# A change to a kernel

A Trainium2 kernel in raw Bass. Each change is traced through the code before it is run; then its result is given, and at the end why.

## The inputs

From the reference program:

~~~python
kernel_name = 'mk_decoder_preln_d2_seqx_r4_6cd10b'
~~~

The reference program's inputs, by name, type and shape:

~~~text
x: float32 [32, 112, 256]
ctx_1024: float32 [32, 375, 256]
mask_1x1xSxS2_if1: int32 [1, 1, 112, 375]
mask_BxS2_bf1: bool [32, 375]
L0_attn_W_in: float32 [256, 1024]
L0_attn_dw_kernel: float32 [4, 512]
L0_attn_pw_kernel: float32 [512, 512]
L0_attn_conv_bias: float32 [512]
L0_attn_W_x: float32 [512, 32]
L0_attn_W_dt: float32 [16, 512]
L0_attn_b_dt: float32 [512]
L0_attn_A_log: float32 [512, 8]
L0_attn_D: float32 [512]
L0_attn_W_out: float32 [512, 256]
L0_xattn_wq: float32 [256, 256]
L0_xattn_bq: float32 [256]
L0_xattn_wk: float32 [256, 256]
L0_xattn_bk: float32 [256]
L0_xattn_wv: float32 [256, 256]
L0_xattn_bv: float32 [256]
L0_xattn_wo: float32 [256, 256]
L0_xattn_bo: float32 [256]
L0_ffn_Wg: float32 [256, 8]
L0_ffn_We: float32 [256, 256]
L0_ffn_be: float32 [256]
L1_attn_w_qkv: float32 [768, 256]
L1_attn_w_conv1: float32 [256]
L1_xattn_Wq: float32 [256, 256]
L1_xattn_Wk: float32 [256, 256]
L1_xattn_Wv: float32 [256, 256]
L1_xattn_Wo: float32 [256, 256]
L1_xattn_bo: float32 [256]
L1_ffn_q_w: float32 [256, 256]
L1_ffn_q_b: float32 [256]
L1_ffn_k_w: float32 [256, 128]
L1_ffn_k_b: float32 [128]
L1_ffn_v_w: float32 [256, 128]
L1_ffn_v_b: float32 [128]
L1_ffn_o_w: float32 [256, 256]
L1_ffn_o_b: float32 [256]
L1_ffn_router_w: float32 [256, 8]
L1_ffn_router_b: float32 [8]
L1_ffn_w1: float32 [8, 256, 512]
L1_ffn_b1: float32 [8, 512]
L1_ffn_w2: float32 [8, 512, 256]
L1_ffn_b2: float32 [8, 256]
~~~

## The kernel

This version passes the check below. Parts that the changes do not touch are left out, as marked.

~~~python
from contextlib import ExitStack
import math
import numpy as np
import concourse.bass as bass
from concourse import mybir
F32 = mybir.dt.float32
BF16 = mybir.dt.bfloat16
I32 = mybir.dt.int32
ALU = mybir.AluOpType
ACT = mybir.ActivationFunctionType
AX_X = mybir.AxisListType.X
B, S, D = 32, 112, 256
SK = 375
KC, KP = 3, 125
DC = D // 128
H, DK = 16, 16
# ... lines 17 to 34 left out
def reuse(eng, sem, count):
    if not (isinstance(count, int) and count <= 0):
        eng.wait_ge(sem, count)
# ... lines 38 to 73 left out
    E, G = 8, 4
# ... lines 75 to 113 left out
class KeysAndValues:
    def __init__(self, nc, name, ctx_t, weights):
        self.ctx_t, self.weights = ctx_t, weights
        self.keys = nc.dram_tensor(name + "keys_rows", (B, 128, DC, SK), F32).ap()
        self.values = nc.dram_tensor(name + "values_rows", (B, KP, KC, H, DK + 1), F32).ap()
class MambaWeights:
    def __init__(self, scope, w):
        DI, N, IC, LOW = 512, 8, 4, 32
# ... lines 122 to 137 left out
def load_and_fold(nc, keep, x_in, name, w, w_eff, mamba_w, later):
    DI, TAPS = 512, 4
# ... lines 140 to 142 left out
    with ExitStack() as stack:
# ... lines 144 to 148 left out
        bank = [psum(f"bank{n}", [128, 512]) for n in range(2 * TAPS)]
# ... lines 150 to 182 left out
        def _(pe):
            pe.wait_ge(loaded, 48)
            for tap in range(TAPS):
                pe.wait_ge(scaled_ready, tap + 1)
                for m in range(DC):
                    for c in range(IC):
                        last = pe.matmul(bank[2 * tap + m][:, 0:DI], scaled[:, tap, c, m * 128:(m + 1) * 128], pw[:, c, :],
# ... lines 190 to 192 left out
        def _(act):
            for tap in range(TAPS):
                for m in range(DC):
                    act.wait_ge(folded, DC * tap + m + 1)
                    act.activation(w_eff[:, tap, m, :], bank[2 * tap + m][:, 0:DI], ACT.Copy)
# ... lines 198 to 206 left out
def mamba_groups(nc, keep, name, mamba_w, w_eff, ahead):
    G = 4
    GROUPS = B // G
    T = G * S
    DI, N, R, TAPS = 512, 8, 16, 4
# ... lines 212 to 216 left out
    GATES, TURN, CONV, OUT_A, DELTAS, OUT_B, FRONTS = 0, 4, 6, 10, 11, 15, 16
    with ExitStack() as stack:
# ... lines 219 to 228 left out
        context, keys_out, values_out = sb("context", [128, 2, DC, SK]), sb("keys_out", [128, DC, SK]), sb("values_out", [KP, KC, H, DK + 1])
# ... lines 230 to 263 left out
        def used(g, u):
            if not isinstance(g, int):
# ... lines 266 to 355 left out
        def _(pe):
# ... lines 357 to 359 left out
            def turn_rows(g):
                pe.wait_ge(normed_ready, G * (g + 2))
                for c in range(DC):
                    bank = front(g, TURN + c)
                    for b in range(G):
                        last = pe.transpose(bank[:, b * S:(b + 1) * S], normed[:, b, c * 128:(c + 1) * 128], keep.ident[0:S, 0:S])
                    last.then_inc(front_done[(TURN + c) % 2], 1)
            def gate(g, chunks):
                for m in chunks:
                    bank = front(g, GATES + m)
                    for c in range(DC):
                        last = pe.matmul(by_batch(bank[:, 0:T]), w_gate[:, c, m * 128:(m + 1) * 128], normed_t[:, c, :, PAD:],
                                         start=c == 0, stop=c == DC - 1)
                    last.then_inc(front_done[(GATES + m) % 2], 1)
            def convolve(g, m):
# ... lines 375 to 377 left out
                bank = front(g, CONV + m)
                for tap in range(TAPS):
                    for c in range(DC):
                        last = pe.matmul(by_batch(bank[:, 0:T]), w_eff[:, tap, c, m * 128:(m + 1) * 128], normed_t[:, c, :, tap:tap + S],
# ... lines 382 to 390 left out
            def deltas(g):
                pe.wait_ge(low_read, g + 2)
                for m in range(IC):
                    band = slice(LOW * m, LOW * (m + 1))
                    bank = front(g, DELTAS + m)
                    pe.matmul(bank[:, 0:T], w_dt[band, :], low[band, :],
                              start=True, stop=True).then_inc(front_done[(DELTAS + m) % 2], 1)
            def project_out(g, k, half):
                u = OUT_B if half else OUT_A
                pe.wait_ge(gated, g)
                bank = front(g, u)
                for r in range(2):
                    b = 2 * half + r
                    for c in range(IC):
                        last = pe.matmul(bank[0:S, r * D:(r + 1) * D], y[:, k, c, b * S:(b + 1) * S], w_out[:, c, :],
                                         start=c == 0, stop=c == IC - 1)
                last.then_inc(front_done[u % 2], 1)
            def keys_and_values(g, r):
# ... lines 409 to 416 left out
                for part, chunks in ((2, (0, 1)), (3, (2,))):
                    reuse(pe, kv_read, KV_PARTS * (t - 1) + part + 1)
                    for j, kc in enumerate(chunks):
                        for c in range(DC):
                            last = pe.matmul(kv_bank[part][0:KP, j * D:(j + 1) * D], context[:, r % 2, c, kc * KP:(kc + 1) * KP], wv[:, c, :],
# ... lines 422 to 464 left out
        def _(act):
# ... lines 466 to 473 left out
            def read_rows(g):
                for c in range(DC):
                    act.activation(normed_t[:, c, :, PAD:], by_batch(front(g, TURN + c)[:, 0:T]), ACT.Copy).then_inc(front_read[(TURN + c) % 2], 1)
# ... lines 477 to 480 left out
            def skip(g, k):
                for c in range(IC):
                    last = act.activation(y[:, k, c, :], inner[:, c, :], ACT.Copy, scale=skip_w[:, c:c + 1])
# ... lines 484 to 488 left out
            def read_low(g):
                act.wait_ge(low_done, g + 2)
                reuse(act, low_stored, 16 * (g + 1))
                act.activation(low[:, :], low_bank[:, 0:T], ACT.Copy).then_inc(low_read, 1)
            def read_keys_and_values(t):
                bk = ahead.weights.bk
                for m in range(DC):
# ... lines 496 to 499 left out
                    else:
                        act.activation(keys_out[:, m, :], kv_bank[m][:, 0:SK], ACT.Copy).then_inc(kv_read, 1)
                act.wait_ge(kv_done, KV_PARTS * t + 3)
                reuse(act, values_stored, 16 * t)
                act.activation(values_out[:, 0:2, :, 0:DK], kv_bank[2][0:KP, 0:2 * D].rearrange("p (c h v) -> p c h v", c=2, h=H),
                               ACT.Copy).then_inc(kv_read, 1)
                act.wait_ge(kv_done, KV_PARTS * (t + 1))
                act.activation(values_out[:, 2, :, 0:DK], kv_bank[3][0:KP, 0:D].rearrange("p (h v) -> p h v", h=H),
                               ACT.Copy).then_inc(kv_read, 1)
            def softplus(g):
                reuse(act, decay_ready, N * (g + 1))
                for m in range(IC):
                    bank = front(g, DELTAS + m)
                    act.activation(delta[:, m, :], bank[:, 0:T], ACT.Relu, bias=b_dt[:, m:m + 1])
                    act.activation(soft[:, m, :], bank[:, 0:T], ACT.Abs, bias=b_dt[:, m:m + 1]).then_inc(front_read[(DELTAS + m) % 2], 1)
# ... lines 515 to 657 left out
def cross_attention(nc, keep, name, ctx_t, weights, mask, masked_t, key_mask, agent, later, stored):
    with ExitStack() as stack:
# ... lines 660 to 665 left out
        else:
            keys = [scope.sb(f"keys{n}", [128, DC, SK]) for n in range(2)]
            values = [scope.sb(f"values{n}", [KP, KC, H, DK + 1]) for n in range(2)]
# ... lines 669 to 671 left out
        if mask is not None:
            masks_raw = scope.sb("mask_raw", [S, SK], mybir.dt.int32), scope.sb("masked_raw", [KP, KC, S], mybir.dt.int32)
        else:
            masks_raw = scope.sb("mask_raw", [S, B, SK], mybir.dt.uint8), None
        def load_ahead(sp):
# ... lines 677 to 682 left out
            if mask is not None:
                sp.dma_start(masks_raw[0][:, :], mask).then_inc(masks_in, 16)
                sp.dma_start(masks_raw[1][:, :, :], masked_t.rearrange("(c p) s -> p c s", c=KC)).then_inc(masks_in, 16)
# ... lines 686 to 698 left out
def attention_queries(nc, keep, name, queries_t, weights, out_bias, load_ahead):
    G = 4
    GROUPS = B // G
    T = G * S
    with ExitStack() as stack:
# ... lines 704 to 710 left out
        turn_bank = [[psum(f"turn_bank{n}{c}", [128, 512]) for c in range(DC)] for n in range(2)]
# ... lines 712 to 715 left out
        normed_ready, turned, turned_read = sem("normed_ready"), sem("turned"), sem("turned_read")
# ... lines 717 to 731 left out
        def _(pe):
            def turn(i):
                n = i % 2
                reuse(pe, turned_read, DC * (i - 1))
                for c in range(DC):
                    for b in range(G):
                        pe.wait_ge(normed_ready, G * i + b + 1)
                        last = pe.transpose(turn_bank[n][c][:, b * S:(b + 1) * S], normed[n][:, b, c * 128:(c + 1) * 128],
                                            keep.ident[0:S, 0:S])
                    last.then_inc(turned, 1)
# ... lines 742 to 764 left out
        def _(act):
            def read_rows(i):
                n = i % 2
                reuse(act, queries_done[DC - 1], i - 1)
                for c in range(DC):
                    act.wait_ge(turned, DC * i + c + 1)
                    act.activation(normed_t[n][:, c, :], turn_bank[n][c][:, 0:T], ACT.Copy).then_inc(turned_read, 1)
            act.wait_ge(loaded, LOADED)
            act.wait_ge(bias_done, 1)
            act.activation(out_bias[:, :], bias_bank[0:S, 0:D], ACT.Copy).then_inc(bias_ready, 1)
            read_rows(0)
            for i in range(GROUPS):
# ... lines 777 to 782 left out
                else:
                    act.activation(out, query_bank[0][:, 0:T], ACT.Copy).then_inc(queries_read[0], 1)
        @block.vector
        def _(dve):
            def rows(i):
                n = i % 2
                reuse(dve, turned, DC * (i - 1))
# ... lines 790 to 804 left out
def agent_values_and_queries(nc, keep, name, queries_t, weights, out_bias, agent, load_ahead):
    G = 4
    GROUPS = B // G
    T = G * S
    with ExitStack() as stack:
# ... lines 810 to 817 left out
        turn_bank = [psum(f"turn_bank{c}", [128, 512]) for c in range(DC)]
# ... lines 819 to 823 left out
        normed_ready, turned, turned_read = sem("normed_ready"), sem("turned"), sem("turned_read")
# ... lines 825 to 843 left out
        def _(pe):
# ... lines 845 to 850 left out
            def turn(i):
                reuse(pe, turned_read, DC * i)
                for c in range(DC):
                    for b in range(G):
                        pe.wait_ge(normed_ready, G * i + b + 1)
                        last = pe.transpose(turn_bank[c][:, b * S:(b + 1) * S], normed[i % 2][:, b, c * 128:(c + 1) * 128], keep.ident[0:S, 0:S])
                    last.then_inc(turned, 1)
# ... lines 858 to 879 left out
        def _(act):
# ... lines 881 to 883 left out
            def normalise_rows(i):
                act.wait_ge(shift_ready, i + 1)
                reuse(act, turned, DC * (i - 1))
# ... lines 887 to 889 left out
            def read_rows(i):
                reuse(act, queries_done[DC - 1], i - 1)
                for c in range(DC):
                    act.wait_ge(turned, DC * i + c + 1)
                    act.activation(normed_t[i % 2][:, c, :], turn_bank[c][:, 0:T], ACT.Copy).then_inc(turned_read, 1)
            def read_queries(i):
                act.wait_ge(queries_done[0], i + 1)
                act.activation(queries_t[:, 0, here(i), :].rearrange("p b s -> p (b s)"), query_bank[0][:, 0:T], ACT.Copy).then_inc(queries_read[0], 1)
            act.wait_ge(bias_done, 1)
            act.activation(out_bias[:, :], query_bank[0][0:S, 0:D], ACT.Copy).then_inc(bias_ready, 1)
# ... lines 900 to 949 left out
def attention_heads(nc, keep, name, queries_t, heads_out, ctx_t, weights, source, stored, masks_raw, masks_in, replaced):
    NQ, G = 4, 4
    VW = DK + 1
    VP = 32
    T = G * S
    LAST = NQ * B
    projected = stored is None
    with ExitStack() as stack:
# ... lines 958 to 962 left out
        if projected:
            context, context_in = source
            keys = [sb(f"keys{n}", [128, DC, SK]) for n in range(2)]
            values = [sb(f"values{n}", [KP, KC, H, VP]) for n in range(2)]
# ... lines 967 to 972 left out
        probs = [sb(f"probs{n}", [S, G, SK]) for n in range(2)]
        probs_t = [sb(f"probs_t{n}", [KP, KC, T]) for n in range(2)]
        sums_t = sb("sums_t", [128, NQ * S])
        inverse = sb("inverse", [S, H])
        if replaced:
            masked = sb("masked", [S, SK])
            masked_on_keys = sb("masked_on_keys", [KP, KC, S])
            added = [sb("added", [S, SK])] * 2
            any_masked = sb("any_masked", [S, 1])
            masked_values = [sb(f"masked_values{n}", [S, H, VW]) for n in range(2)]
# ... lines 983 to 989 left out
        turn_bank = [psum(f"turn_bank{n}", [128, 512]) for n in range(2)]
        proj_bank = psum("proj_bank", [128, 512])
        sums_bank = psum("sums_bank", [128, 512])
        sums_psum = proj_bank[0:S, 0:H * VP].rearrange("p (h v) -> p h v", h=H)
        weights_in, constants, masks = weights.loaded, sem("constants"), sem("masks")
        key_row_ready, key_mask_started, key_mask_added = sem("key_row_ready"), sem("key_mask_started"), sem("key_mask_added")
        proj_done, proj_read, queries_ready = sem("proj_done"), sem("proj_read"), sem("queries_ready")
        scores_done, max_started, max_ready, negmax_ready, probs_ready = (
            sem(n) for n in ("scores_done", "max_started", "max_ready", "negmax_ready", "probs_ready"))
        turned, turned_by_dve, turned_by_act, weighed = (
            sem(n) for n in ("turned", "turned_by_dve", "turned_by_act", "weighed"))
# ... lines 1001 to 1003 left out
        PLACES = ["masked_values"] * replaced + ["keys0", "keys1", "values01"] * projected + ["sums"] + ["values2"] * projected
        def place(t, what):
            if isinstance(t, int) and t < 0:
                return ["keys0", "keys1", "values01", "values2"].index(what)
            if isinstance(t, int) and t == 0:
                return 4 * projected + [p for p in PLACES if p != "sums"].index(what)
            before = 4 * projected + len(PLACES) - 1
            if isinstance(t, int) and t >= B - 1:
                late = ["masked_values"] * replaced + ["sums"]
                at = late.index(what) if t == B - 1 else len(late)
                return before + len(PLACES) * (B - 2) + at
            return before + len(PLACES) * (t - 1) + PLACES.index(what)
        def live(t, c, lag):
            return not isinstance(t, int) or 0 <= NQ * t + c - lag < LAST
        def has(t):
            return not isinstance(t, int) or 0 <= t < B
# ... lines 1020 to 1029 left out
        def _(sp):
            def load_context(t, s):
                sp.wait_ge(proj_done, place(t - 3, "values2") + 1)
# ... lines 1033 to 1038 left out
            load = load_context if projected else load_keys_and_values
# ... lines 1040 to 1045 left out
        def _(pool):
# ... lines 1047 to 1059 left out
            def weigh_masked(t, s):
                pool.wait_ge(masked_exp_ready, t + 1)
                first = isinstance(t, int) and t == 0
                pool.wait_ge(proj_read, place(t, "masked_values" if first else "sums") + 1)
                pool.tensor_tensor(masked_part[:, :, :], masked_values[s][:, :, :],
                                   masked_exp[:, :].unsqueeze(2).broadcast_to([S, H, VW]), ALU.mult).then_inc(masked_part_ready, 1)
            def row_of(t, s):
                if has(t + 1):
                    if not replaced:
                        add_key_mask(t + 1, 1 - s)
                    spread_queries(t + 1, 1 - s)
                if replaced and has(t - 1):
                    weigh_masked(t - 1, 1 - s)
            pool.wait_ge(weights_in, N_WEIGHTS)
            pool.wait_ge(masks_in, 32 if replaced else 16)
            if replaced:
                pool.tensor_scalar(masked[:, :], mask_raw[:, :], 0.0, None, ALU.is_equal).then_inc(masks, 1)
                pool.tensor_scalar(masked_on_keys[:, :, :], masked_raw[:, :, :], 0.0, None, ALU.is_equal).then_inc(masks, 1)
                pool.wait_ge(masks, 1)
                pool.tensor_scalar(added[0][:, :], masked[:, :], -BIG, None, ALU.mult).then_inc(masks, 1)
            all_rows(pool, row_of)
        @block.tensor
        def _(pe):
            def project(t, s, what):
                reuse(pe, proj_read, place(t, what))
                if what == "masked_values":
                    if not projected:
                        pe.wait_ge(values_in[s], 8 * (t - s) + 16)
                    for kc in range(KC):
                        last = pe.matmul(proj_bank[0:S, 0:H * VW], masked_on_keys[:, kc, :], values[s][:, kc, :, 0:VW],
                                         start=kc == 0, stop=kc == KC - 1)
                elif what in ("keys0", "keys1"):
                    m = int(what == "keys1")
                    if m == 0:
                        pe.wait_ge(context_in[1 - s], 8 * (t + 1 - (1 - s)) + 16)
                    for c in range(DC):
                        last = pe.matmul(proj_bank[:, 0:SK], wk[:, c, m * 128:(m + 1) * 128], context[1 - s][:, c, :],
                                         start=c == 0, stop=c == DC - 1)
                elif what in ("values01", "values2"):
                    for j, kc in enumerate((0, 1) if what == "values01" else (2,)):
                        for c in range(DC):
                            last = pe.matmul(proj_bank[0:KP, j * D:(j + 1) * D], context[1 - s][:, c, kc * KP:(kc + 1) * KP],
                                             wv[:, c, :], start=c == 0, stop=c == DC - 1)
                else:
                    pe.wait_ge(sums_ready, t)
                    for c in range(NQ):
                        last = pe.transpose(proj_bank[0:S, c * 128:(c + 1) * 128], sums_t[:, c * S:(c + 1) * S], keep.ident[:, :])
                last.then_inc(proj_done, 1)
            def score(t, s, c):
                q = NQ * t + c
                if c == 0:
                    pe.wait_ge(queries_ready, t + 1)
                    if projected:
                        pe.wait_ge(proj_read, place(t - 1, "keys1") + 1)
                    else:
                        pe.wait_ge(keys_in[s], 8 * (t - s) + 16)
                reuse(pe, max_ready, G * q)
                m, j = c // 2, c % 2
                for g in range(G):
# ... lines 1119 to 1124 stand in the diff
                    reuse(pe, turned_by_act, q)
                elif kc == 1:
                    reuse(pe, turned_by_dve, 2 * q)
                else:
                    pe.wait_ge(turned_by_dve, 2 * q + 1)
                for g in range(G):
                    last = pe.transpose(turn_bank[(par + kc) % 2][0:KP, g * S:(g + 1) * S],
                                        probs[par][:, g, kc * KP:(kc + 1) * KP], keep.ident[0:S, 0:S])
                last.then_inc(turned, 1)
            def weigh(q, t, s, c):
                par = c % 2
                if c == 0:
                    reuse(pe, sums_ready, t)
                    if projected:
# ... lines 1139 to 1146 stand in the diff
                        last = pe.matmul(sums_bank[32 * g:32 * g + width, c * S:(c + 1) * S], values[s][:, kc, G * c + g, :],
                                         probs_t[par][:, kc, g * S:(g + 1) * S], start=kc == 0, stop=kc == KC - 1)
                last.then_inc(weighed, 1)
            def row_of(t, s):
                for c in range(NQ):
                    q = NQ * t + c
# ... lines 1153 to 1168 stand in the diff
                        score(forward, s if c < 3 else 1 - s, (c + 1) % NQ)
            pe.wait_ge(weights_in, N_WEIGHTS)
            pe.wait_ge(constants, 2)
            if replaced:
                pe.wait_ge(masks, 3)
            all_rows(pe, row_of)
        @block.vector
        def _(dve):
            def add_mask_and_max(q, t, s, par, g):
                if g == 0:
                    if not replaced:
                        dve.wait_ge(key_mask_added, t + 1)
                    dve.wait_ge(scores_done, q + 1)
                    reuse(dve, probs_ready, G * (q - 1))
                    dve.sem_inc(max_started, 1)
                dve.tensor_tensor_reduce(scores[par][:, g, :], score_bank[g][0:S, 0:SK], added[s][:, :], 1.0, -BIG,
                                         ALU.add, ALU.max, row_max[par][:, g:g + 1]).then_inc(max_ready, 1)
            def negate_max(q, t, s, c, par):
                dve.wait_ge(max_ready, G * (q + 1))
                if replaced and c == 0:
                    reuse(dve, masked_exp_ready, t - 1)
                dve.tensor_scalar(negmax[s][:, G * c:G * (c + 1)], row_max[par][:, :], floor[:, :], -1.0,
                                  ALU.max, ALU.mult).then_inc(negmax_ready, 1)
            def read_turned(q, par, kc):
# ... lines 1193 to 1199 stand in the diff
                    dve.wait_ge(masked_part_ready, t + 1)
                    dve.tensor_tensor(heads_sum[:, :, :], sums_psum[:, :, 0:VW], masked_part[:, :, :], ALU.add).then_inc(proj_read, 1)
                    dve.wait_ge(proj_read, place(row_t, "sums") + 1)
                    total = heads_sum
                else:
                    total = sums_psum
                dve.reciprocal(inverse[:, :], total[:, :, DK]).then_inc(inverse_ready, 1)
                dve.wait_ge(inverse_ready, t + 1)
                last = dve.tensor_tensor(heads_out[:, bass.ds(t, 1), :].rearrange("p o (h v) -> p (o h) v", h=H), total[:, :, 0:DK],
                                         inverse[:, :].unsqueeze(2).broadcast_to([S, H, DK]), ALU.mult)
                if not replaced:
                    last.then_inc(proj_read, 1)
            def row_of(t, s):
                for c in range(NQ):
                    q = NQ * t + c
                    par = c % 2
                    if live(t, c, 0):
                        add_mask_and_max(q, t, s, par, 0)
# ... lines 1218 to 1231 stand in the diff
            else:
                dve.memset(sums_bank[:, 0:NQ * S // 2], 0.0).then_inc(constants, 1)
                dve.memset(sums_bank[:, NQ * S // 2:NQ * S], 0.0).then_inc(constants, 1)
            if replaced:
                dve.wait_ge(masks, 3)
                dve.reduce_max(any_masked[:, :], masked[:, :], AX_X).then_inc(constants, 1)
                dve.wait_ge(constants, 3)
                dve.tensor_scalar(any_masked[:, :], any_masked[:, :], -1.0, BIG, ALU.add, ALU.mult).then_inc(constants, 1)
                dve.wait_ge(constants, 4)
                dve.tensor_scalar(floor[:, :], any_masked[:, :], -1e-9, None, ALU.add).then_inc(constants, 1)
            else:
                dve.memset(floor[:, :], -BIG).then_inc(constants, 1)
            dve.wait_ge(constants, 5 if replaced else 3)
            all_rows(dve, row_of)
        @block.scalar
        def _(act):
            def read_projection(t, s, what):
                act.wait_ge(proj_done, place(t, what) + 1)
                if what == "masked_values":
                    reuse(act, masked_part_ready, t - 1)
                    act.activation(masked_values[s][:, :, :].rearrange("p h v -> p (h v)"), proj_bank[0:S, 0:H * VW],
                                   ACT.Copy).then_inc(proj_read, 1)
                elif what in ("keys0", "keys1"):
                    m = int(what == "keys1")
                    reuse(act, scores_done, NQ * t)
                    if b_k is not None:
                        act.activation(keys[1 - s][:, m, :], proj_bank[:, 0:SK], ACT.Identity, bias=bk[:, m:m + 1]).then_inc(proj_read, 1)
                    else:
                        act.activation(keys[1 - s][:, m, :], proj_bank[:, 0:SK], ACT.Copy).then_inc(proj_read, 1)
                else:
                    reuse(act, weighed, NQ * t)
                    if what == "values01":
                        act.activation(values[1 - s][:, 0:2, :, 0:DK], proj_bank[0:KP, 0:2 * D].rearrange("p (c h v) -> p c h v", c=2, h=H),
                                       ACT.Copy).then_inc(proj_read, 1)
                    else:
                        act.activation(values[1 - s][:, 2, :, 0:DK], proj_bank[0:KP, 0:D].rearrange("p (h v) -> p h v", h=H),
                                       ACT.Copy).then_inc(proj_read, 1)
            def exponentials(q, t, s, c, g):
                par = c % 2
                if g == 0:
                    act.wait_ge(negmax_ready, q + 1)
# ... lines 1273 to 1282 stand in the diff
                act.activation(masked_exp[:, :], negmax[s][:, :], ACT.Exp, bias=keep.masked_score[0:S, :]).then_inc(masked_exp_ready, 1)
            def read_sums(t):
                act.wait_ge(weighed, NQ * (t + 1))
                reuse(act, proj_done, place(t, "sums") + 1) if not (isinstance(t, int) and t < 1) else None
                act.activation(sums_t[:, :], sums_bank[:, 0:NQ * S], ACT.Copy).then_inc(sums_ready, 1)
            def row_of(t, s):
# ... lines 1289 to 1304 stand in the diff
                        masked_exponentials(t - 1, 1 - s)
                    if c == 2 and has(t - 1):
                        read_sums(t - 1)
            act.wait_ge(weights_in, N_WEIGHTS)
            all_rows(act, row_of)
def attention_output(nc, keep, name, heads_out, wo, out_bias):
    G = 4
    GROUPS = B // G
    T = G * S
    with ExitStack() as stack:
        scope = Scope(nc, stack, name)
        sb, psum, sem = scope.sb, scope.psum, scope.sem
        heads_t = [sb(f"heads_t{n}", [128, DC, T]) for n in range(2)]
        turn_bank = [[psum(f"turn_bank{n}{c}", [128, 512]) for c in range(DC)] for n in range(2)]
        out_bank = [psum(f"out_bank{n}", [128, 512]) for n in range(4)]
        deviation, eps_root = sb("deviation", [S, B]), sb("eps_root", [S, 1])
        turned, turned_read, out_done, out_read = (sem(n) for n in ("turned", "turned_read", "out_done", "out_read"))
        measured, aggregated, rooted = sem("measured"), sem("aggregated"), sem("rooted")
        block = stack.enter_context(nc.Block())
        @block.tensor
        def _(pe):
            def turn(i):
                n = i % 2
                reuse(pe, turned_read, DC * (i - 1))
                for c in range(DC):
                    for b in range(G):
                        last = pe.transpose(turn_bank[n][c][:, b * S:(b + 1) * S], heads_out[:, G * i + b, c * 128:(c + 1) * 128],
                                            keep.ident[0:S, 0:S])
                    last.then_inc(turned, 1)
            def project(i):
                n = i % 2
                pe.wait_ge(turned_read, DC * (i + 1))
                for half in range(2):
                    u = 2 * i + half
                    reuse(pe, out_read, u - 3)
                    for k in range(2):
                        b = 2 * half + k
                        for c in range(DC):
                            last = pe.matmul(out_bank[u % 4][0:S, k * D:(k + 1) * D], heads_t[n][:, c, b * S:(b + 1) * S], wo[:, c, :],
                                             start=c == 0, stop=c == DC - 1)
                    last.then_inc(out_done, 1)
            turn(0)
            for i in range(GROUPS):
# ... lines 1348 to 1351 left out
        def _(act):
            act.activation(eps_root[:, :], keep.eps[0:S, :], ACT.Sqrt)
            for i in range(GROUPS):
                n = i % 2
                reuse(act, out_done, 2 * (i - 1))
                for c in range(DC):
                    act.wait_ge(turned, DC * i + c + 1)
                    act.activation(heads_t[n][:, c, :], turn_bank[n][c][:, 0:T], ACT.Copy).then_inc(turned_read, 1)
# ... lines 1360 to 1384 left out
def switch_and_agent(nc, keep, name, weights, agent, later):
    E = 8
    CAP = B * S // E
    G = 4
    GROUPS = B // G
    T = G * S
    ROUTING, SCALING = 11, 5
    with ExitStack() as stack:
# ... lines 1393 to 1428 left out
        normed_ready, turned, turned_read = sem("normed_ready"), sem("turned"), sem("turned_read")
# ... lines 1430 to 1445 left out
        def _(pe):
            def turn_rows(g):
                pe.wait_ge(normed_ready, G * (g + 1))
                reuse(pe, tokens_t_ready, DC * (g - 3))
                for c in range(DC):
                    for b in range(G):
                        last = pe.transpose(turn_psum[c][:, b * S:(b + 1) * S], normed[g % 2][:, b, c * 128:(c + 1) * 128], keep.ident[0:S, 0:S])
                    last.then_inc(turned, 1)
# ... lines 1454 to 1502 left out
            for c in range(DC):
                last = pe.transpose(banks[:, 1, c * B:(c + 1) * B], key_probs[:, c * 128:(c + 1) * 128], keep.ident[0:B, 0:B])
# ... lines 1505 to 1511 left out
            pe.transpose(banks[:, 5, 0:S], own_probs[:, :, :].rearrange("p r b -> p (r b)"), keep.ident[0:S, 0:S]).then_inc(own_step, 1)
# ... lines 1513 to 1520 left out
            pe.transpose(banks[0:S, 1, 0:4 * B], token_probs[:, :], keep.ident[:, :]).then_inc(pe_step, 1)
# ... lines 1522 to 1529 left out
            for c in range(DC):
                last = pe.transpose(banks[:, 1, c * 4 * B:(c + 1) * 4 * B], mixed[:, c * 128:(c + 1) * 128], keep.ident[:, :])
# ... lines 1532 to 1537 left out
        def _(act):
            def normalise_rows(g):
                reuse(act, turned, DC * (g - 1))
# ... lines 1541 to 1550 left out
            def read_rows(g):
                reuse(act, expert_done, 2 * (g - 1))
                for c in range(DC):
                    act.wait_ge(turned, DC * g + c + 1)
                    act.activation(normed_t[g % 2][:, c, :], turn_psum[c], ACT.Copy).then_inc(turned_read, 1)
            def read_tokens(g):
                for c in range(DC):
                    act.wait_ge(tokens_turned, DC * g + c + 1)
                    act.activation(tokens_t[:, c, g, :].rearrange("p (b s) -> p b s", b=G), turn_sum_psum[c][:, :, 0:S], ACT.Copy)
                    act.activation(token_sum[:, c, G * g:G * (g + 1)], turn_sum_psum[c][:, :, S], ACT.Copy).then_inc(tokens_t_ready, 1)
# ... lines 1561 to 1563 left out
            def weigh_bias(g):
                act.wait_ge(routing, ROUTING * (g + 1))
                for t in range(G * g, G * (g + 1)):
                    reuse(act, bias_added, t - G + 1)
                    act.activation(weighted_b[t % G][:, :], expert_b[:, :], ACT.Copy, scale=weight[:, t:t + 1]).then_inc(bias_weighted, 1)
# ... lines 1569 to 1573 left out
            for t in range(GROUPS + 2):
# ... lines 1575 to 1586 left out
                if t == 0:
                    act.wait_ge(agent_w_done, 1)
                    act.activation(agent_row[:, :], banks[0:S, 7, 0:D], ACT.Copy, scale=float(D) ** -0.5).then_inc(agent_w_ready, 1)
# ... lines 1590 to 1594 left out
            act.activation(key_probs_t[:, :, :].rearrange("p c b -> p (c b)"), banks[:, 1, 0:DC * B], ACT.Copy).then_inc(act_step, 1)
            act.wait_ge(pe_step, 3)
            act.wait_ge(wide_cleared, 2)
            act.activation(channel_wide[:, :, :, :].rearrange("p c b j -> p c (b j)")[:, :, 0:B * B:B + 1],
                           banks[:, 2, 0:DC * B].rearrange("p (c b) -> p c b", c=DC), ACT.Copy).then_inc(act_step, 1)
# ... lines 1600 to 1602 left out
            act.activation(weights_wide[:, :].rearrange("p (g i) -> p i g", g=GROUPS)[:, 0:G * (B + 1):B + 1, :],
                           banks[0:S, 1, 0:G * (B + 1)].rearrange("p (r i) -> p r i", r=G)[:, :, 0:B:G], ACT.Copy).then_inc(act_step, 1)
            act.wait_ge(pe_step, 6)
            act.activation(mixed[:, :], banks[:, 2, 0:D], ACT.Copy).then_inc(act_step, 1)
            act.wait_ge(pe_step, 7)
            act.activation(gathered[:, :, :], banks[:, 1, 0:DC * 4 * B].rearrange("p (c b) -> p c b", c=DC), ACT.Copy).then_inc(act_step, 1)
            act.wait_ge(pe_step, 8)
            act.activation(agent_v[:, :], banks[:, 3, 0:D], ACT.Copy)
        @block.gpsimd
        def _(pool):
            pool.memset(power[:, :], -0.5).then_inc(power_set, 1)
            pool.wait_ge(power_set, 1)
            for some in (slice(0, G), slice(G, B)):
                pool.tensor_copy(turner[:, some, 0:S], keep.ident[0:S, 0:S].unsqueeze(1).broadcast_to([S, some.stop - some.start, S])).then_inc(turner_ready, 1)
# ... lines 1617 to 1626 left out
        def _(dve):
# ... lines 1628 to 1704 left out
            def softmax(source, exps_of, probs, stat, first):
# ... lines 1706 to 1712 left out
                dve.tensor_scalar(probs, exps_of, stat[:, 3:4], None, ALU.mult).then_inc(dve_step, 1)
# ... lines 1714 to 1763 left out
def latent_attention(nc, keep, name, w, weights, free_slot, moe):
    E, G = moe.E, 4
    GROUPS = B // G
    LAT = H * KPH
    T = G * S
    OUT = D + E
    TURN, KEY, QUERY, FRONTS = 0, 2, 3, 4
    with ExitStack() as stack:
# ... lines 1772 to 1790 left out
        probs_t = [[sb(f"probs_t{n}{side}", [S, 2, 4, S]) for side in range(2)] for n in range(2)]
# ... lines 1792 to 1807 left out
        by_key_done, probs_ready, weighed, summed = (sem(n) for n in ("by_key_done", "probs_ready", "weighed", "summed"))
# ... lines 1809 to 1823 left out
        def has(t):
            return not isinstance(t, int) or 0 <= t < B
# ... lines 1826 to 1843 left out
        def _(pool):
# ... lines 1845 to 1861 left out
            def step(t, g, k, last_group):
                if has(t + 1):
# ... lines 1864 to 1875 left out
        def _(pe):
            def turn_rows(g, c):
                pe.wait_ge(normed_ready, G * g + G)
                reuse(pe, front_read, FRONTS * g + TURN + c)
                for b in range(G):
                    last = pe.transpose(front_bank[:, b * S:(b + 1) * S], normed[:, b, c * 128:(c + 1) * 128], keep.ident[0:S, 0:S])
# ... lines 1882 to 1918 left out
            def turn_max(t):
                pe.wait_ge(max_ready, 2 * t + 2)
                pe.transpose(max_psum, row_max[:, :, :].rearrange("p r j -> p (r j)"), keep.ident[0:S, 0:S]).then_inc(max_turned, 1)
            def weigh(t, par):
                pe.wait_ge(probs_ready, 2 * t + 2)
                pe.wait_ge(values_ready, t + 1)
                reuse(pe, heads_ready, t)
                for p in range(4):
                    for c in range(4):
                        last = pe.matmul(heads_psum[32 * c:32 * (c + 1), :], values[par][:, c, 32 * p:32 * (p + 1)],
                                         probs_t[par][p // 2][:, c // 2, 2 * (c % 2) + p % 2, :], start=p == 0, stop=p == 3)
                last.then_inc(weighed, 1)
            def total(t, par):
                for p in range(4):
                    for c in range(4):
                        last = pe.matmul(sums_psum[32 * c:32 * (c + 1), :], own_ones[:, p, :],
                                         probs_t[par][p // 2][:, c // 2, 2 * (c % 2) + p % 2, :], start=p == 0, stop=p == 3)
# ... lines 1936 to 1939 left out
            def step(t, g, k, last_group):
                par = k % 2
                if has(t):
# ... lines 1943 to 1946 left out
                if has(t - 1):
                    reuse(pe, probs_ready, 2 * t - 2)
                    score_by_key(t - 1, (k - 1) % (2 * G), 1)
                    take_max(t - 1)
                if has(t - 2):
# ... lines 1952 to 1955 left out
                if has(t):
# ... lines 1957 to 1959 left out
                    reuse(pe, probs_ready, 2 * t - 1)
# ... lines 1961 to 1964 left out
                if has(t - 3):
                    reuse(pe, out_read, t - 3) if not has(t) else None
                    project_out(t - 3, 1 - par)
                if has(t - 2):
                    total(t - 2, par)
                if has(t):
# ... lines 1971 to 1988 left out
        def _(act):
# ... lines 1990 to 1998 left out
            def read_turned(g, par, c):
                act.wait_ge(front_done, FRONTS * g + TURN + c + 1)
                act.activation(normed_t[par][:, c, :], front_bank[:, 0:T], ACT.Copy).then_inc(front_read, 1)
# ... lines 2002 to 2004 left out
            def exponentials(t, par, side):
# ... lines 2006 to 2008 left out
                act.activation(probs_t[par][side][:, :, :, :], by_key[side], ACT.Exp).then_inc(probs_ready, 1)
            def step(t, g, k, last_group):
                if has(t - 1):
# ... lines 2012 to 2016 left out
                if k % G < 2:
                    read_turned(g + 1, to, k % G)
# ... lines 2019 to 2022 left out
                if k % G >= 2 and has(G * (g + 2)):
# ... lines 2024 to 2027 left out
            for c in range(DC):
                read_turned(0, 0, c)
# ... lines 2030 to 2035 left out
        def _(dve):
# ... lines 2037 to 2061 left out
            def step(t, g, k, last_group):
                par = k % 2
                if has(t - 3):
                    divide(t - 3, 1 - par)
                if has(t):
# ... lines 2067 to 2069 left out
                if has(t - 3):
                    read_out(t - 3)
                if has(t):
# ... lines 2073 to 2090 left out
def experts(nc, keep, name, w, slots, moe, out):
    E, F, FC, TILES, SLOTS = moe.E, moe.F, moe.FC, moe.TILES, moe.SLOTS
    STARTS = B * S // SLOTS
    N = 2 * B
    NQ, Q = 4, N // 4
    G = 4
    X_SLOTS, Y_SLOTS, R_SLOTS = 4, 4, 4
    WIDE = Q * NQ * SLOTS
    with ExitStack() as stack:
# ... lines 2100 to 2113 left out
        place, place_i, slot_i = free(S, N), free(S, N).bitcast(I32), free(S, N).bitcast(I32)
# ... lines 2115 to 2144 left out
        turned, x_t_ready, hidden_done, w1_fetched = (sem(n) for n in ("turned", "x_t_ready", "hidden_done", "w1_fetched"))
# ... lines 2146 to 2194 left out
        def _(pool):
# ... lines 2196 to 2199 left out
            def gather(j):
                reuse(pool, turned, j - X_SLOTS + 1)
# ... lines 2202 to 2218 left out
        def _(pe):
            def load_owner(j):
                return pe.value_load(owner_i[0:1, bass.ds(j, 1)], min_val=0, max_val=E - 1)
            def turn_rows(j, k):
                pe.wait_ge(gathered[k], 16 * ((j - k) // 4 + 1) if isinstance(j, int) else 4 * (j - k) + 16)
                reuse(pe, x_t_ready, j - 1)
                for c in range(DC):
                    last = pe.transpose(x_bank[k % 2][:, c * SLOTS:(c + 1) * SLOTS], x[k][:, c * 128:(c + 1) * 128], keep.ident[:, :])
                last.then_inc(turned, 1)
# ... lines 2228 to 2243 left out
            def step(j, k, owner_before, owner_here):
                if owner_here is not None:
                    hide(j, k)
                    if not isinstance(j, int) or j + 1 < TILES:
# ... lines 2248 to 2268 left out
        def _(act):
            def load_owner(j):
                return act.value_load(owner_i[0:1, bass.ds(j, 1)], min_val=0, max_val=E - 1)
            def fetch(j, k, expert):
                reuse(act, hidden_done, j - 1)
                act.sem_inc(fetch_started, 1)
                act.activation(w1_here[k % 2][:, :, :],
                               moe.w1[:, bass.ds(expert, 1), :, :].rearrange("p o c f -> p (o c) f"), ACT.Copy).then_inc(w1_fetched, 1)
# ... lines 2277 to 2303 left out
        def _(dve):
# ... lines 2305 to 2335 left out
            def number_places():
# ... lines 2337 to 2355 left out
                dve.reduce_sum(place[:, :], picked_place[:, :, :, :].rearrange("p c b e -> p (c b) e"), AX_X).then_inc(routing, 1)
                dve.wait_ge(routing, 22)
                dve.tensor_copy(place_i[:, :], place[:, :]).then_inc(routing, 1)
# ... lines 2359 to 2363 left out
                dve.tensor_tensor(in_tile[:, :], place[:, :], in_slot[:, :], ALU.subtract).then_inc(routing, 1)
# ... lines 2365 to 2400 left out
            def read_turned(j, k):
                dve.wait_ge(turned, j + 1)
                reuse(dve, hidden_done, j - 1)
                dve.tensor_copy(x_t[k % 2][:, :, :].rearrange("p c s -> p (c s)"), x_bank[k % 2][:, 0:DC * SLOTS]).then_inc(x_t_ready, 1)
            def read_y(j, k, expert):
                dve.wait_ge(y_done, j + 1)
                if not (isinstance(j, int) and j < 4):
                    dve.wait_ge(scattered[k], 16 * (j // 4) if isinstance(j, int) else 4 * (j - k))
# ... lines 2409 to 2411 left out
            def step(j, k, owner_before, owner_here):
                if owner_here is not None:
                    if not isinstance(j, int) or j + 1 < TILES:
                        read_turned(j + 1, (k + 1) % 4)
# ... lines 2416 to 2446 left out
            read_turned(0, 0)
# ... lines 2448 to 2450 left out
class Keep:
    def __init__(self, nc, stack, ident_in):
# ... lines 2453 to 2457 left out
        self.ident = scope.sb("ident", [128, 128])
# ... lines 2459 to 2462 left out
        with nc.Block() as block:
            @block.sync
            def _(sp):
                sp.dma_start(self.ident[:, :], ident_in).then_inc(loaded, 16)
# ... lines 2467 to 2472 left out
def decoder(nc, t, out):
    with ExitStack() as stack:
        keep = Keep(nc, stack, t["ident"])
# ... lines 2476 to 2489 left out
def kernel(**inputs):
# ... lines 2491 to 2497 left out
    place = np.array([DK * (8 * (p // 8) + 2 * (p % 4) + p // 4 % 2) + v for p in range(H) for v in range(DK)])
# ... lines 2499 to 2506 left out
    arrays = {
        "x": a["x"], "ident": np.eye(128, dtype=np.float32), "own_head": own_head, "own_latent_head": own_latent_head, "own_max": own_max, "no_row": np.zeros(D, np.float32),
# ... lines 2509 to 2517 left out
        "x0_wq_t": t_(a["L0_xattn_wq"]), "x0_wk_t": t_(a["L0_xattn_wk"]), "x0_wv_t": np.ascontiguousarray(t_(a["L0_xattn_wv"])[:, place]),
        "x0_wo_t": np.ascontiguousarray(t_(a["L0_xattn_wo"])[place]), "x0_bq_cols": cols(a["L0_xattn_bq"]), "x0_bk_cols": cols(a["L0_xattn_bk"]),
        "x0_bv_cols": cols(a["L0_xattn_bv"][place]), "x0_bo": a["L0_xattn_bo"],
        "x1_wq_t": t_(a["L1_xattn_Wq"]), "x1_wk_t": t_(a["L1_xattn_Wk"]), "x1_wv_t": np.ascontiguousarray(t_(a["L1_xattn_Wv"])[:, place]),
        "x1_wo_t": np.ascontiguousarray(t_(a["L1_xattn_Wo"])[place]), "x1_bo": a["L1_xattn_bo"],
# ... lines 2523 to 2546 left out
~~~

## The check

Each version is built for the chip and then run in the instruction-level simulator with its race detector on. The run must end, and the outputs must be finite and agree with the reference within bounds. A version can fail by a data race, a semaphore race, a deadlock, NaN or inf, wrong values, a read of memory that it has not written, or a refusal by the build. The simulator fills memory that was never written with NaN and refuses most reads of bytes that still belong to an earlier tile.

## Change 1, to the kernel above

~~~diff
--- before.py
+++ after.py
@@ -1119,6 +1119,23 @@
                     band = slice(32 * g, 32 * (g + 1))
                     last = pe.matmul(score_bank[g][0:S, 0:SK], queries[s][band, m, j, :], keys[s][band, m, :], start=True, stop=True)
                 last.then_inc(scores_done, 1)
+            def turn_apart(q, t, c, kc):
+                par = c % 2
+                if kc == 0:
+                    pe.wait_ge(probs_ready, G * (q + 1))
+                    reuse(pe, turned_by_dve, q)
+                elif kc == 1:
+                    reuse(pe, turned_by_act, 2 * q - 1)
+                else:
+                    reuse(pe, turned_by_act, 2 * q)
+                    if c == 0 and replaced and has(t):
+                        pe.wait_ge(proj_read, place(t, "masked_values") + 1)
+                    if c == 3 and has(t - 1):
+                        pe.wait_ge(proj_read, place(t, "sums") + 1)
+                bank = (turn_bank + [proj_bank])[kc]
+                for g in range(G):
+                    last = pe.transpose(bank[0:KP, g * S:(g + 1) * S], probs[par][:, g, kc * KP:(kc + 1) * KP], keep.ident[0:S, 0:S])
+                last.then_inc(turned, 1)
             def turn(q, par, kc):
                 if kc == 0:
                     pe.wait_ge(probs_ready, G * (q + 1))
@@ -1139,8 +1156,8 @@
                         pe.wait_ge(proj_read, place(t - 1, "values2") + 1)
                     else:
                         pe.wait_ge(values_in[s], 8 * (t - s) + 16)
-                pe.wait_ge(turned_by_dve, 2 * (q + 1))
-                pe.wait_ge(turned_by_act, q + 1)
+                pe.wait_ge(turned_by_dve, (2 if projected else 1) * (q + 1))
+                pe.wait_ge(turned_by_act, (1 if projected else 2) * (q + 1))
                 for kc in range(KC):
                     for g in range(G):
                         width = VP if projected else VW
@@ -1153,16 +1170,21 @@
                     if live(t, c, 3):
                         back = t - 1 if c < 3 else t
                         weigh(q - 3, back, (1 - s) if c < 3 else s, (c + 1) % NQ)
+                    if not projected and (c == 0 and replaced and has(t) or c == 3 and has(t - 1)):
+                        reuse(pe, turned_by_act, 2 * (q - 2))
                     if c == 0 and replaced and has(t):
                         project(t, s, "masked_values")
                     if c == 3 and has(t - 1):
                         project(t, s, "sums")
-                    if live(t, c, 2):
+                    if not projected and live(t, c, 2):
+                        for kc in range(KC):
+                            turn_apart(q - 2, t, c, kc)
+                    if projected and live(t, c, 2):
                         turn(q - 2, c % 2, 0)
                         turn(q - 2, c % 2, 1)
-                    if has(t + 1) and projected:
+                    if projected and has(t + 1):
                         project(t, s, ("keys0", "keys1", "values01", "values2")[c])
-                    if live(t, c, 2):
+                    if projected and live(t, c, 2):
                         turn(q - 2, c % 2, 2)
                     if live(t, c, -1):
                         forward = t if c < 3 else t + 1
@@ -1193,7 +1215,7 @@
                 dve.wait_ge(turned, KC * q + kc + 1)
                 if kc == 0:
                     reuse(dve, weighed, q - 1)
-                dve.tensor_copy(probs_t[par][:, kc, :], turn_bank[(par + kc) % 2][0:KP, 0:T]).then_inc(turned_by_dve, 1)
+                dve.tensor_copy(probs_t[par][:, kc, :], turn_bank[(par + kc) % 2 if projected else kc][0:KP, 0:T]).then_inc(turned_by_dve, 1)
             def divide(t, row_t):
                 dve.wait_ge(proj_done, place(row_t, "sums") + 1)
                 if replaced:
@@ -1218,14 +1240,14 @@
                         add_mask_and_max(q, t, s, par, 1)
                     if c == 3 and has(t - 1):
                         divide(t - 1, t)
-                    if live(t, c, 2):
+                    if projected and live(t, c, 2):
                         read_turned(q - 2, par, 0)
                     if live(t, c, 0):
                         add_mask_and_max(q, t, s, par, 2)
                         add_mask_and_max(q, t, s, par, 3)
                         negate_max(q, t, s, c, par)
                     if live(t, c, 2):
-                        read_turned(q - 2, par, 2)
+                        read_turned(q - 2, par, 2 if projected else 0)
             if projected:
                 for s in range(2):
                     dve.memset(values[s][:, :, :, :], 1.0).then_inc(constants, 1)
@@ -1273,10 +1295,11 @@
                     reuse(act, turned, KC * (q - 1))
                 act.activation(probs[par][:, g, :], scores[par][:, g, :], ACT.Exp,
                                bias=negmax[s][:, G * c + g:G * c + g + 1]).then_inc(probs_ready, 1)
-            def read_turned(q, par):
-                act.wait_ge(turned, KC * q + 2)
+            def read_turned(q, par, kc):
+                act.wait_ge(turned, KC * q + kc + 1)
                 reuse(act, weighed, q - 1)
-                act.activation(probs_t[par][:, 1, :], turn_bank[(par + 1) % 2][0:KP, 0:T], ACT.Copy).then_inc(turned_by_act, 1)
+                bank = turn_bank[(par + 1) % 2] if projected else (turn_bank + [proj_bank])[kc]
+                act.activation(probs_t[par][:, kc, :], bank[0:KP, 0:T], ACT.Copy).then_inc(turned_by_act, 1)
             def masked_exponentials(t, s):
                 act.wait_ge(negmax_ready, NQ * (t + 1))
                 reuse(act, masked_part_ready, t)
@@ -1289,16 +1312,20 @@
                 for c in range(NQ):
                     q = NQ * t + c
                     back, back_s, back_c = (t, s, c - 1) if c > 0 else (t - 1, 1 - s, NQ - 1)
-                    if c == 0 and replaced and has(t):
+                    if projected and c == 0 and replaced and has(t):
                         read_projection(t, s, "masked_values")
                     if live(t, c, 1):
                         exponentials(q - 1, back, back_s, back_c, 0)
                         exponentials(q - 1, back, back_s, back_c, 1)
+                    if not projected and c == 0 and replaced and has(t):
+                        read_projection(t, s, "masked_values")
                     if live(t, c, 2):
-                        read_turned(q - 2, c % 2)
+                        read_turned(q - 2, c % 2, 1)
                     if live(t, c, 1):
                         exponentials(q - 1, back, back_s, back_c, 2)
                         exponentials(q - 1, back, back_s, back_c, 3)
+                    if not projected and live(t, c, 2):
+                        read_turned(q - 2, c % 2, 2)
                     if has(t + 1) and projected:
                         read_projection(t, s, ("keys0", "keys1", "values01", "values2")[c])
                     if c == 1 and replaced and has(t - 1):
~~~

### Trace

1. Hunks in order.
 - PE gains `turn_apart`: three transposes into `(turn_bank + [proj_bank])[kc]`, with waits on `turned_by_dve`, `turned_by_act` and `proj_read`.
 - `weigh`: the thresholds become 1 and 2 per q when not `projected`.
 - PE `row_of`: a new `reuse(pe, turned_by_act, 2 * (q - 2))` before the two projections, and the turns split by `projected`.
 - DVE `read_turned`: bank `kc` when not `projected`.
 - DVE `row_of`: only kc 0 is read there when not `projected`, after `negate_max`.
 - ACT `read_turned` takes `kc` and may read `proj_bank`.
 - ACT `row_of`: the `masked_values` read moves behind two exponentials, and a kc 2 read is added at the end of the exponentials.

2. Counts per q on the not-projected path. DVE increments `turned_by_dve` once (kc 0), ACT increments `turned_by_act` twice (kc 1, kc 2), and PE increments `turned` three times. `weigh` waits for q+1 and 2(q+1), which are exactly the three copies of q. All of `probs_t[par]` is covered. On the projected path the factors stay 2 and 1, as before.

3. Bank reuse in `turn_apart`. For q = 0 the counts 0, -1 and 0 are skipped by `reuse`. For q = 1, kc 0 waits `turned_by_dve` >= 1, kc 1 waits `turned_by_act` >= 1 (kc 1 of q 0), and kc 2 waits >= 2 (kc 2 of q 0). For q = 50 the numbers are 50, 99 and 100. ACT increments in the order kc 1, kc 2, so each threshold names the right read. `reuse(pe, turned_by_dve, q)` and `reuse(pe, turned_by_act, 2 * q - 1)` close the turn banks, the first `turn_bank[0]` and the second `turn_bank[1]`.

4. Does a projection in `proj_bank` get overwritten by kc 2 before it is read? The places with `replaced` and not `projected`: `PLACES` is `["masked_values", "sums"]` and `before` is 1. Row 0 gives masked_values 0; row 1 gives 1 and sums 2; row 31 gives 61 and 62; row 32 gives sums 1+60+2 = 63. kc 2 at c == 0 waits `place(t, "masked_values") + 1`, and at c == 3 waits `place(t, "sums") + 1`. ACT increments `proj_read` on its masked_values copy, and DVE on its add out of `sums_psum` (or, when not `replaced`, on the final multiply). These are the projections' readers, so the overwrite is ordered.

5. Does a projection overwrite a kc 2 transpose that ACT has not read? Before the projection at q = 4t + c, the last `turn_apart` was for q-3. Its two ACT reads bring the count to 2(q-2). At t = 1, c = 0, q = 4: the wait is 4, from q' = 0 and 1. At t = 1, c = 3, q = 7: the wait is 10, from q' = 0..4. In the middle rows the threshold is exactly what is needed.

6. Middle-row ordering for a cycle, at step q. PE does weigh(q-3), the projection, turn(q-2), score(q+1). Its probs come from ACT's exponentials(q-2) in ACT's step q-1. At c == 0, kc 2 needs ACT's masked_values copy, which ACT reaches after exponentials(q-1, 0..1). Those need `negmax_ready` q, from DVE's step q-1 on scores(q-1), and `turned` 3(q-2), issued in PE's step q-1. None of that needs kc 2 of the current step. At c == 3, `divide` sits before DVE's adds 2 and 3 and needs only the sums transpose already issued, plus `masked_part_ready` from Pool (ACT c == 1). No cycle arises in the middle rows.

7. The last row. Is t = B = 32 run? The final q is 127, and `weigh(q - 3, ...)` for it needs q = 130, which is t = 32, c = 2. The sums of row 31 are then projected at t = 32, c = 3, as `if c == 3 and has(t - 1): project(t, s, "sums")` says. `place` also has a branch for t > B-1. So the row runs, although the body of `all_rows` is left out.

8. Numbers at t = 32. `LAST` = 128. `live(32, c, 2)` is 0 <= 126 + c < 128, true for c = 0 and 1 only. ACT's `read_turned` runs for q' = 126 and 127 there, and for no larger q'. Across the run that is 128 values of q', two increments each, so `turned_by_act` ends at 256. The printed lines hold no other increment of it.

9. The new wait at t = 32, c = 3. The condition `not projected and (... or c == 3 and has(t - 1))` is true, because has(31) is true. q = 4*32 + 3 = 131, so `reuse(pe, turned_by_act, 2 * (q - 2))` waits for 2 * 129 = 258. Does `reuse` drop it? It skips only a count that is an integer <= 0; 258 is kept, and a symbolic count is kept too. The semaphore stops at 256, two short.

10. Consequence. PE stops before `project(32, s, "sums")`, so `proj_done` never reaches that place. DVE's `divide(31, 32)` starts with `dve.wait_ge(proj_done, place(row_t, "sums") + 1)` and waits too. Nothing later on PE releases it. ACT has no remaining turned read in that row, so no engine can supply the missing two.

11. Is this path taken? `projected = stored is None`, and `KeysAndValues` builds `keys_rows` and `values_rows`, which `mamba_groups` fills ahead of a cross-attention (`keys_and_values`, `values_stored`). `cross_attention` takes `stored`. The call in `decoder` is left out, but a stored layer is what those buffers serve. Both values of `replaced` reach c == 3, so the wait is met either way.

12. Operand legality of the rest. The ACT copy from `proj_bank[0:KP, 0:T]` takes 125 partitions and 448 fp32, which fits one bank; the transposes are fp32 into PSUM by PE. The Trainium skill's PSUM page lets ScalarE read PSUM and forbids two engines in one bank at once; the waits of steps 3 to 5 keep PE and the reader apart in `proj_bank`. Nothing illegal appears.

13. Weighing. The banks are ordered, and the counts are right wherever turns are still live. In the drain row the projection wait grows with q past the last turn: 258 wanted against 256 available. This holds on every schedule, with no race found ahead of it. The forecast is a hang at the end of the first stored cross-attention.

Verdict before the run: it deadlocks (chance of passing: 4 in 100).

### Result

The version deadlocked.

~~~text
DeadlockException: Deadlock detected!
simulate(): machine quiescent with 5 timeline(s) still parked — deadlock:
  The program has branches, so an instruction said to be still to come may never run.
  Core 0: PE is stuck at I-6170 (EventSemaphore, just before kernel.py:1106): xa0_h_turned_by_act (Sem125) is 256 and must be >= 258. Everything found on this core that adds to it has run; ACT I-7070 (Activation, kernel.py:1302) is the last in program order.
  Core 0: ACT is stuck at I-7083 (EventSemaphore, just after kernel.py:1310): barrier_Pool_Activation_PE_DVE_SP_release (Sem97) is 0 and must be >= 1. PL I-7092 (EventSemaphore, just before kernel.py:33) would add 4, but comes 1 instruction after I-7091, where PL is stuck; 19 more instructions would add to it.
  Core 0: PL is stuck at I-7091 (EventSemaphore, just before kernel.py:33): barrier_Pool_Activation_PE_DVE_SP_gather (Sem96) is 2 and must be >= 4. ACT I-7095 (Drain, just before kernel.py:1380) would add 1, but comes 1 instruction after I-7083, where ACT is stuck; 77 more instructions would add to it.
  Core 0: DVE is stuck at I-6631 (EventSemaphore, just before kernel.py:1223): xa0_h_proj_done (Sem115) is 63 and must be >= 64. PE I-6174 (Matmult, kernel.py:1106) would add 1, but comes 4 instructions after I-6170, where PE is stuck.
  Core 0: SP is stuck at I-7089 (EventSemaphore): barrier_Pool_Activation_PE_DVE_SP_release (Sem97) is 0 and must be >= 1. PL I-7092 (EventSemaphore, just before kernel.py:33) would add 4, but comes 1 instruction after I-7091, where PL is stuck; 19 more instructions would add to it.
~~~

## Trying a fix

Step 9 found it: PE holds I-6170 with `xa0_h_turned_by_act` at 256 against 258, and DVE's `xa0_h_proj_done` at 63 against 64 follows. When `has(t)` is false, the threshold must stop at `2 * LAST`, the reads that exist; the wait itself must stay.

~~~diff
--- before.py
+++ after.py
@@ -1172,5 +1172,5 @@
                         weigh(q - 3, back, (1 - s) if c < 3 else s, (c + 1) % NQ)
                     if not projected and (c == 0 and replaced and has(t) or c == 3 and has(t - 1)):
-                        reuse(pe, turned_by_act, 2 * (q - 2))
+                        reuse(pe, turned_by_act, 2 * (q - 2) if has(t) else 2 * LAST)
                     if c == 0 and replaced and has(t):
                         project(t, s, "masked_values")
~~~

At t = 32 the wait becomes 256, which ACT reaches, and it still covers the kc 2 read of q = 127 before the sums transpose takes `proj_bank`. Rows with `has(t)` keep their threshold, at most 250 for c == 3. PE then releases `divide(31, 32)`. The remaining risk is a later attention with `replaced` false, which the hang kept from running; its printed `place` counts and waits agree, so a pass is likely. Chance of passing: 88 in 100.

The patched version passed the check.

The run confirms that the hang is gone and that ACT's two reads of q = 127 suffice for the last sums projection; the patched version was not run on a chip. It is a cure: the wait stays exact and nothing of the change is given up. That the wait itself must stay was too strong: at t = 32, c = 2, `weigh` for q = 127 already makes PE wait until `turned_by_act` is 2 * 128 = 256, so the patched wait at c == 3 asks for nothing new. That a later attention has `replaced` false is a guess at left-out lines of `decoder`. Single hunks are not proven apart.

## Why change 1 failed

The rule comes from the code: a wait above the total of all increments of its semaphore cannot be met. A chip would hang too, since the Trainium skill's page on debugging hangs lists unsatisfiable semaphore waits as a cause.

Before the change, on this path all three transposes of a q went to `turn_bank`, so the projections shared `proj_bank` with no turn, and `reuse(pe, proj_read, place(t, what))` was the whole guard on reusing that bank.

The trace in hindsight. Steps 8 and 9 decided it, and step 10's DVE wait recounts as well. Step 7 inferred that t = 32 runs although `all_rows` is left out, and step 11 inferred the not-projected path although the call in `decoder` is left out; PE's wait under the name `xa0_h` settles both. DVE's wait on `proj_done` also shows that `replaced` was true there, since without it the place of the last sums would be 31. The pass of the patched version agrees with steps 3 to 6, which found the banks ordered and no cycle in the middle rows.

To carry over. When a wait is added whose threshold grows with the pipeline index, evaluate it in the drain steps, where the producer's own liveness test has ended, and compare it with the semaphore's final total.
